# A change to a kernel

A Trainium2 kernel in raw Bass. Each change is traced through the code before it is run; then its result is given, and at the end why.

## The inputs

The reference program's inputs, by name, type and shape:

~~~text
x: float32 [8, 512, 512]
ctx_1024: float32 [8, 120, 512]
mask_Bx1xSxS2_ik1: int32 [8, 1, 512, 120]
L0_xattn_wq: float32 [512, 512]
L0_xattn_bq: float32 [512]
L0_xattn_wk: float32 [512, 512]
L0_xattn_bk: float32 [512]
L0_xattn_wv: float32 [512, 512]
L0_xattn_bv: float32 [512]
L0_xattn_wo: float32 [512, 512]
L0_xattn_bo: float32 [512]
L0_ffn_w1: float32 [2048, 512]
L0_ffn_b1: float32 [2048]
L0_ffn_w2: float32 [512, 2048]
L0_ffn_b2: float32 [512]
~~~

## The kernel

This version passes the check below.

~~~python
from contextlib import ExitStack
import concourse.bass as bass
from concourse import mybir
ALU = mybir.AluOpType
ACT = mybir.ActivationFunctionType
F32 = mybir.dt.float32
F32R = mybir.dt.float32r
BF16 = mybir.dt.bfloat16
I32 = mybir.dt.int32
AX_X = mybir.AxisListType.X
P = 128
LN_EPS = 1e-5
RMS_EPS = 1e-5
QUANT_FLOOR = 1e-5
QMAX = 127.0
MASKED_SCORE = 1e-9
MAGIC = 12582912.0
def xattn_bitffn_kernel(nc, x, ctx_in, mask, wq, bq, wk, bk, wv, bv, wo, bo, w1, b1, w2, b2, out):
    NB, S, D = x.shape
    S2 = ctx_in.shape[1]
    F = w1.shape[0]
    HD = 32
    HG = P // HD
    G = D // P
    T = S // P
    KD = D // P
    KF = F // P
    U = G * T
    CH = 512
    FC = F // CH
    GK = HG * S2
    SCALE = float(HD) ** -0.5
    assert S == CH and D == CH and GK <= CH and T == G and FC == 4 and KF == 16
    with ExitStack() as stack:
        def sb(name, shape, dt=F32):
            return stack.enter_context(nc.sbuf_tensor(name, shape, dt))
        def psum(name, shape, dt=F32):
            return stack.enter_context(nc.psum_tensor(name, shape, dt))
        def sem(name):
            return stack.enter_context(nc.semaphore(name))
        ident = sb("ident", [P, P])
        ident_b = sb("ident_b", [P, P], BF16)
        neg_half = sb("neg_half", [P, T])
        masked_c = sb("masked_c", [P, 1])
        bq_col = sb("bq_col", [P, G])
        bk_col = sb("bk_col", [P, G])
        bv_col = sb("bv_col", [P, G])
        bo_row = sb("bo_row", [P, D])
        b1_row = sb("b1_row", [P, F])
        b2_row = sb("b2_row", [P, D])
        wq_h = sb("wq_h", [P, KD, D], F32R)
        wq_l = sb("wq_l", [P, KD, D], F32R)
        wo_h = sb("wo_h", [P, KD, D], F32R)
        wo_l = sb("wo_l", [P, KD, D], F32R)
        wk_s = sb("wk_s", [P, KD, D])
        wv_s = sb("wv_s", [P, KD, D])
        w1T = sb("w1T", [P, KD, F], BF16)
        w2T = sb("w2T", [P, KF, D], BF16)
        w_abs = sb("w_abs", [P, 2, 4])
        w_mean = sb("w_mean", [P, 2])
        w_inv = sb("w_inv", [P, 2])
        w_deq = sb("w_deq", [P, 2])
        hid = sb("hid", [P, 2, F])
        probT = sb("probT", [P, 2, HG, S])
        x2 = sb("x2", [P, T, D])
        xn = sb("xn", [P, T, D])
        xnT_h = sb("xnT_h", [P, KD, S], F32R)
        xnT_l = sb("xnT_l", [P, KD, S], F32R)
        kblk = sb("kblk", [P, G, HG, S2])
        v_s = sb("v_s", [S2, D])
        hidden_key = sb("hidden_key", [P, T, S2], I32)
        qT = sb("qT", [P, G, S])
        ctx_s = qT[0:S2, G - 1]
        prob = sb("prob", [P, 4, GK])
        ctxT = prob[:, 2].rearrange("p (k c) -> p k c", k=KD)
        oT_h = sb("oT_h", [P, G, S], F32R)
        oT_l = sb("oT_l", [P, G, S], F32R)
        nmax = sb("nmax", [P, 4, HG])
        psums = sb("psums", [P, 4, HG])
        pinv = sb("pinv", [P, 4, HG])
        neg_one = sb("neg_one", [P, HG])
        bn1 = sb("bn1", [P, T, 6])
        mv1 = sb("mv1", [P, T, 2])
        veps1 = sb("veps1", [P, T])
        rstd1 = sb("rstd1", [P, T])
        bn2 = sb("bn2", [P, T, 6])
        mv2 = sb("mv2", [P, T, 2])
        ln2 = sb("ln2", [P, 6, T])
        y = sb("y", [P, T, D])
        yq = sb("yq", [P, 4, T])
        y_deq = sb("y_deq", [P, T])
        q_x = sb("q_x", [P, T, D], BF16)
        q_xT = sb("q_xT", [P, KD, P], BF16)
        hs = sb("hs", [P, 7, T])
        h_deq = sb("h_deq", [P, T])
        q_h = sb("q_h", [P, F], BF16)
        q_hT = sb("q_hT", [P, KF, P], BF16)
        ones = q_hT[:, 0:2].rearrange("p k q -> p (k q)").bitcast(F32)
        ps_s = [psum(f"ps_s{i}", [P, CH]) for i in range(3)]
        ps_t = [psum(f"ps_t{i}", [P, CH]) for i in range(2)]
        ps_a = psum("ps_a", [P, CH])
        ps_f = [psum(f"ps_f{i}", [P, CH]) for i in range(2)]
        names = """wq_in wk_in wv_in wo_in piece0_in piece1_in wq_high wq_split wo_high wo_split bias_in bias_col_in x_loaded res_loaded ctx_loaded mask_loaded out0 out1 out2 out3
            consts_pool consts_dve waits_over bias_ready
            w_abs_done w_sum_full w_clipped w_magic wT_full wT_evac w_stats kblk_zero xT_low oT_low
            ln1_part ln1_stats ln1_veps ln1_rstd xn_ready xres_ready hidden_ready
            kv_full ctx_evac k_evac v_evac pt_full pt_evac qo_full qo_evac
            sc_full sc_masked sc_max exp_done inv_ready prob_ready
            wo_full x2_ready ln2_part ln2_stats ln2_math
            y_ready y_abs y_scales y_magic qx_ready x2b2_ready
            f_full f_evac gelu_done sq_done h_abs h_rms h_scales h_magic qh_ready""".split()
        s = {n: sem(n) for n in names}
        per = dict(x_loaded=16, res_loaded=16, ctx_loaded=16, mask_loaded=16, out0=16, out1=16, out2=16, out3=16,
                   ln1_part=T, ln1_stats=T, ln1_veps=1, ln1_rstd=1, xn_ready=T, xres_ready=T, hidden_ready=1,
                   kv_full=3, ctx_evac=1, k_evac=1, v_evac=1, pt_full=KD + U, pt_evac=KD + U, qo_full=2 * G, qo_evac=2 * G, xT_low=KD, oT_low=G,
                   sc_full=U, sc_masked=U, sc_max=U, exp_done=U, inv_ready=U, prob_ready=U,
                   wo_full=T, x2_ready=T, ln2_part=T, ln2_stats=T, ln2_math=7,
                   y_ready=T, y_abs=T, y_scales=6, y_magic=T, qx_ready=T, x2b2_ready=T,
                   f_full=8 * T, f_evac=8 * T, gelu_done=T, sq_done=T, h_abs=T, h_rms=2 * T, h_scales=4 * T,
                   h_magic=T, qh_ready=T)
        credit = dict(f_evac=2, qh_ready=2)
        def wait(eng, name, batch, k):
            v = batch * per[name] + (k + credit.get(name, 0))
            if not isinstance(v, int) or v > 0:
                eng.wait_ge(s[name], v)
        def wait_apart(eng, name, batch, k):
            v = batch * per[name] + (k + credit.get(name, 0))
            if isinstance(v, int):
                eng.wait_ge(s[name], v)
            else:
                eng.wait_ge(s[name], v).then_inc(s["waits_over"], 1)
        LAG = 3
        QO = [("q", 0), ("q", 1), ("q", 2), ("o", 0), ("q", 3), ("o", 1), ("o", 2), ("o", 3)]
        FU = []
        for t in range(T + 1):
            if t < T:
                FU += [("xT", t, 0)] + [("z", t, c) for c in range(FC)]
            if t > 0:
                FU += [("hT", t - 1, 0), ("hT", t - 1, 1), ("y", t - 1, 0)]
        x_v = x.rearrange("b (t p) d -> b p t d", p=P)
        w1_v = w1.rearrange("(j c p) d -> j p c d", p=P, c=KF // 4)
        w2_v = w2.rearrange("(j p) f -> j p f", p=P)
        WP = 4
        mask_v = mask.rearrange("b o (t p) k -> (b o) p t k", p=P)
        out_v = out.rearrange("b (t p) d -> b t p d", p=P)
        block = stack.enter_context(nc.Block())
        @block.sync
        def _(sp):
            sp.dma_start(xn[:], x_v[0]).then_inc(s["x_loaded"], 16)
            sp.dma_start(ctx_s, ctx_in[0]).then_inc(s["ctx_loaded"], 16)
            sp.dma_start(y[:], wq.rearrange("(k p) n -> p k n", p=P)).then_inc(s["wq_in"], 16)
            for v, dst in ((bq, bq_col), (bk, bk_col), (bv, bv_col)):
                sp.dma_start(dst[:], v.rearrange("(g p) -> p g", p=P), allow_slow_non_contiguous=True
                             ).then_inc(s["bias_col_in"], 16)
            for name, w, dst in (("wk_in", wk, wk_s), ("wv_in", wv, wv_s)):
                sp.dma_start(dst[:], w.rearrange("(k p) n -> p k n", p=P)).then_inc(s[name], 16)
            sp.dma_start(hidden_key[:], mask_v[0]).then_inc(s["mask_loaded"], 16)
            def load_piece(n):
                if 2 <= n < 2 * WP + 2:
                    sp.wait_ge(s["w_abs_done"], n - 1)
                elif n >= 2:
                    sp.wait_ge(s["wT_full"], 4 * (n - 2 * WP - 1))
                m, j = divmod(n % (2 * WP), WP)
                if m == 0:
                    dst, src = hid[:, n % 2].rearrange("p (c d) -> p c d", d=D), w1_v[j]
                else:
                    dst, src = hid[:, n % 2], w2_v[j]
                sp.dma_start(dst, src).then_inc(s[f"piece{n % 2}_in"], 16)
            load_piece(0)
            load_piece(1)
            sp.wait_ge(s["wq_split"], 1)
            sp.dma_start(y[:], wo.rearrange("(k p) n -> p k n", p=P)).then_inc(s["wo_in"], 16)
            for v, dst in ((bo, bo_row), (b1, b1_row), (b2, b2_row)):
                sp.dma_start(dst[:], v.rearrange("(a d) -> a d", a=1).to_broadcast([P, v.shape[0]])
                             ).then_inc(s["bias_in"], 16)
            sp.dma_start(x2[:], x_v[0]).then_inc(s["res_loaded"], 16)
            def prefetch(a):
                wait(sp, "pt_full", a, KD)
                sp.dma_start(xn[:], x_v[bass.ds(a + 1, 1)].rearrange("a p t d -> (a p) t d")
                             ).then_inc(s["x_loaded"], 16)
            def prefetch_ctx_and_mask(a):
                wait(sp, "sc_full", a, U)
                sp.dma_start(ctx_s, ctx_in[bass.ds(a + 1, 1)].rearrange("a k d -> (a k) d")
                             ).then_inc(s["ctx_loaded"], 16)
                wait(sp, "sc_masked", a, U)
                sp.dma_start(hidden_key[:], mask_v[bass.ds(a + 1, 1)].rearrange("a p t k -> (a p) t k")
                             ).then_inc(s["mask_loaded"], 16)
            def prefetch_residual(a):
                wait(sp, "x2b2_ready", a, T)
                sp.dma_start(x2[:], x_v[bass.ds(a + 1, 1)].rearrange("a p t d -> (a p) t d")
                             ).then_inc(s["res_loaded"], 16)
            def store(b, tiles):
                for t in tiles:
                    wait(sp, "f_evac", b, FU.index(("y", t, 0)) + 1)
                    sp.dma_start(out_v[bass.ds(b, 1), t].rearrange("a p d -> (a p) d"), y[:, t]
                                 ).then_inc(s[f"out{t}"], 16)
            for n in range(2, 2 * WP):
                load_piece(n)
            prefetch(0)
            for n in range(2 * WP, 4 * WP):
                load_piece(n)
            prefetch_ctx_and_mask(0)
            with sp.Fori(0, NB - 2) as b:
                prefetch_residual(b)
                prefetch(b + 1)
                store(b, range(T - 1))
                prefetch_ctx_and_mask(b + 1)
                store(b, (T - 1,))
            prefetch_residual(NB - 2)
            store(NB - 2, range(T))
            store(NB - 1, range(T))
            for t in range(T):
                wait(sp, f"out{t}", NB - 1, 16)
        @block.tensor
        def _(pe):
            def sum_weights():
                pe.wait_ge(s["w_abs_done"], 2 * WP)
                nc.tensor.matmul(ps_f[0][:, 0:2 * WP], ones, w_abs[:].rearrange("p m j -> p (m j)"),
                                 start=True, stop=True).then_inc(s["w_sum_full"], 1)
            def transpose_piece(n):
                m, j = divmod(n, WP)
                pe.wait_ge(s["w_magic"], n + 1)
                for q in range(4):
                    i = 4 * n + q
                    if i >= 2:
                        pe.wait_ge(s["wT_evac"], i - 1)
                    else:
                        pe.wait_ge(s["w_stats"], 1)
                    for c in range(4):
                        col = c * D + q * P if m == 0 else (4 * q + c) * P
                        last = nc.tensor.transpose(ps_f[i % 2][:, c * P:(c + 1) * P], hid[:, n % 2, col:col + P],
                                                   ident[:])
                    last.then_inc(s["wT_full"], 1)
            def product3(bank, k, kinds, last_k):
                for i, (a, b) in enumerate(kinds):
                    last = nc.tensor.matmul(bank, a, b, start=(k == 0 and i == 0), stop=(last_k and i == 2))
                return last
            def f_bank(b, use):
                n = FU.index(use)
                wait(pe, "f_evac", b, n - 1)
                return ps_f[n % 2]
            def ffn_xT(b, t):
                wait(pe, "qx_ready", b, t + 1)
                bank = f_bank(b, ("xT", t, 0))[:].bitcast(BF16)
                for k in range(KD):
                    last = nc.tensor.transpose(bank[:, k * P:(k + 1) * P], q_x[:, t, k * P:(k + 1) * P], ident_b[:])
                last.then_inc(s["f_full"], 1)
            def ffn_up(b, t):
                wait(pe, "f_evac", b, FU.index(("xT", t, 0)) + 1)
                for c in range(FC):
                    bank = f_bank(b, ("z", t, c))
                    for k in range(KD):
                        last = nc.tensor.matmul(bank[:], q_xT[:, k], w1T[:, k, c * CH:(c + 1) * CH],
                                                start=(k == 0), stop=(k == KD - 1))
                    last.then_inc(s["f_full"], 1)
            def ffn_hT(b, t):
                wait(pe, "qh_ready", b, t + 1)
                for j in range(2):
                    bank = f_bank(b, ("hT", t, j))[:].bitcast(BF16)
                    for i in range(8):
                        f = 8 * j + i
                        last = nc.tensor.transpose(bank[:, i * P:(i + 1) * P], q_h[:, f * P:(f + 1) * P],
                                                   ident_b[:])
                    last.then_inc(s["f_full"], 1)
            def ffn_down(b, t):
                wait(pe, "f_evac", b, FU.index(("hT", t, 1)) + 1)
                bank = f_bank(b, ("y", t, 0))
                for f in range(KF):
                    last = nc.tensor.matmul(bank[:], q_hT[:, f], w2T[:, f], start=(f == 0), stop=(f == KF - 1))
                last.then_inc(s["f_full"], 1)
            def ffn_piece(b, u):
                t, piece = divmod(u, 4)
                if piece == 0:
                    ffn_xT(b, t)
                elif piece == 1:
                    ffn_up(b, t)
                elif t > 0 and piece == 2:
                    ffn_hT(b, t - 1)
                elif t > 0:
                    ffn_down(b, t - 1)
            def a_bank_free(a, n):
                wait(pe, "qo_evac", a, n)
                what, g = QO[n - 1]
                if what == "o":
                    wait(pe, "oT_low", a if n >= 1 else a - 1, g + 1)
            def project_q(a, g):
                n = QO.index(("q", g))
                a_bank_free(a, n)
                if g == 0:
                    wait(pe, "xT_low", a, KD)
                for k in range(KD):
                    wh, wl = wq_h[:, k, g * P:(g + 1) * P], wq_l[:, k, g * P:(g + 1) * P]
                    last = product3(ps_a[:], k, ((wh, xnT_h[:, k]), (wh, xnT_l[:, k]), (wl, xnT_h[:, k])),
                                    k == KD - 1)
                last.then_inc(s["qo_full"], 1)
            def transpose_xn(a, blocks):
                wait(pe, "xn_ready", a, T)
                for k in blocks:
                    wait(pe, "pt_evac", a, k - 1)
                    if k >= 2:
                        wait(pe, "xT_low", a, k - 1)
                    for t in range(T):
                        last = nc.tensor.transpose(ps_t[k % 2][:, t * P:(t + 1) * P], xn[:, t, k * P:(k + 1) * P],
                                                   ident[:])
                    last.then_inc(s["pt_full"], 1)
            def before_units(a, first):
                wait(pe, "ctx_loaded", a, 16)
                wait(pe, "x2_ready", a - 1, 2)
                for k in range(KD):
                    last = nc.tensor.transpose(ps_s[2][:, k * S2:(k + 1) * S2], ctx_s[:, k * P:(k + 1) * P],
                                               ident[0:S2, 0:S2])
                last.then_inc(s["kv_full"], 1)
                if first:
                    pe.wait_ge(s["wq_split"], 1)
                project_q(a, 0)
                wait(pe, "ctx_evac", a, 1)
                wait(pe, "x2_ready", a - 1, T)
                if first:
                    pe.wait_ge(s["wk_in"], 16)
                    pe.wait_ge(s["wv_in"], 16)
                for g in range(G):
                    for k in range(KD):
                        last = nc.tensor.matmul(ps_s[0][:, g * S2:(g + 1) * S2], wk_s[:, k, g * P:(g + 1) * P],
                                                ctxT[:, k], start=(k == 0), stop=(k == KD - 1))
                last.then_inc(s["kv_full"], 1)
                for k in range(KD):
                    last = nc.tensor.matmul(ps_s[1][0:S2, :], ctxT[:, k], wv_s[:, k], start=(k == 0),
                                            stop=(k == KD - 1))
                last.then_inc(s["kv_full"], 1)
            def scores(a, u):
                g, t = divmod(u, T)
                if u == 0:
                    wait(pe, "k_evac", a, 1)
                elif u == 1:
                    wait(pe, "v_evac", a, 1)
                elif u >= 3:
                    wait(pe, "exp_done", a, u - 2)
                if t == 0:
                    wait(pe, "qo_evac", a, QO.index(("q", g)) + 1)
                nc.tensor.matmul(ps_s[u % 3][:, 0:GK], qT[:, g, t * P:(t + 1) * P], kblk[:, g],
                                 start=True, stop=True).then_inc(s["sc_full"], 1)
            def transpose_probs(a, u):
                n = KD + u
                wait(pe, "prob_ready", a, u + 1)
                wait(pe, "pt_evac", a, n - 1)
                if u < 2:
                    wait(pe, "xT_low", a, KD)
                for i in range(HG):
                    last = nc.tensor.transpose(ps_t[n % 2][0:S2, i * P:(i + 1) * P],
                                               prob[:, u % 4, i * S2:(i + 1) * S2], ident[:])
                last.then_inc(s["pt_full"], 1)
            def attend(a, g):
                n = QO.index(("o", g))
                a_bank_free(a, n)
                wait(pe, "pt_evac", a, KD + T * (g + 1))
                for i in range(HG):
                    h = g * HG + i
                    last = nc.tensor.matmul(ps_a[i * HD:(i + 1) * HD, :], v_s[:, h * HD:(h + 1) * HD],
                                            probT[0:S2, g % 2, i], start=True, stop=True)
                last.then_inc(s["qo_full"], 1)
            def project_out(a, tiles, first):
                if tiles[0] == 0:
                    wait(pe, "oT_low", a, G)
                    if first:
                        pe.wait_ge(s["wo_split"], 1)
                for t in tiles:
                    if t < 3:
                        wait(pe, "exp_done", a, U - 2 + t)
                    else:
                        wait(pe, "x2_ready", a, t - 2)
                    for k in range(KD):
                        oh, ol = oT_h[:, k, t * P:(t + 1) * P], oT_l[:, k, t * P:(t + 1) * P]
                        last = product3(ps_s[(t + 1) % 3][:], k, ((oh, wo_h[:, k]), (oh, wo_l[:, k]), (ol, wo_h[:, k])),
                                        k == KD - 1)
                    last.then_inc(s["wo_full"], 1)
            def step(b, attention=True, ffn=True, first=False, more=True):
                a = b + 1
                if attention:
                    before_units(a, first)
                for u in range(U):
                    g, t = divmod(u, T)
                    if attention:
                        scores(a, u)
                    if ffn:
                        ffn_piece(b, u)
                    if first and u == U // 2:
                        sum_weights()
                    if first and u > U // 2:
                        transpose_piece(u - U // 2 - 1)
                    if attention:
                        if t == 0 and g + 1 < G:
                            project_q(a, g + 1)
                        if u >= LAG:
                            transpose_probs(a, u - LAG)
                        if t == 3 and g > 0:
                            attend(a, g - 1)
                if first:
                    transpose_piece(2 * WP - 1)
                if attention:
                    for u in range(U - LAG, U):
                        transpose_probs(a, u)
                    if more:
                        transpose_xn(a + 1, (0, 1))
                    attend(a, G - 1)
                    if more:
                        transpose_xn(a + 1, (2, 3))
                if ffn:
                    ffn_hT(b, T - 1)
                if attention:
                    project_out(a, (0,), first)
                if ffn:
                    ffn_down(b, T - 1)
                if attention:
                    project_out(a, (1, 2, 3), first)
            pe.wait_ge(s["consts_pool"], 2)
            pe.wait_ge(s["consts_dve"], 1)
            transpose_xn(0, range(KD))
            step(-1, ffn=False, first=True)
            with pe.Fori(0, NB - 2) as b:
                step(b)
            step(NB - 2, more=False)
            step(NB - 1, attention=False)
        @block.scalar
        def _(act):
            def evac_pt(a, n):
                wait(act, "pt_full", a, n + 1)
                if n < KD:
                    nc.scalar.copy(xnT_h[:, n], ps_t[n % 2][:]).then_inc(s["pt_evac"], 1)
                else:
                    g, t = divmod(n - KD, T)
                    nc.scalar.copy(probT[0:S2, g % 2, :, t * P:(t + 1) * P],
                                   ps_t[n % 2][0:S2, :].rearrange("p (h q) -> p h q", h=HG)
                                   ).then_inc(s["pt_evac"], 1)
            def evac_qo(a, what, g):
                n = QO.index((what, g))
                wait(act, "qo_full", a, n + 1)
                if what == "q":
                    nc.scalar.activation(qT[:, g], ps_a[:], ACT.Identity, bias=bq_col[:, g:g + 1],
                                         scale=SCALE).then_inc(s["qo_evac"], 1)
                else:
                    nc.scalar.activation(oT_h[:, g], ps_a[:], ACT.Identity, bias=bv_col[:, g:g + 1]
                                         ).then_inc(s["qo_evac"], 1)
            def evac_ctx(a):
                wait(act, "kv_full", a, 1)
                nc.scalar.copy(ctxT, ps_s[2][:, 0:KD * S2].rearrange("p (k c) -> p k c", k=KD)
                               ).then_inc(s["ctx_evac"], 1)
            def evac_v(a):
                wait(act, "kv_full", a, 3)
                nc.scalar.copy(v_s[:], ps_s[1][0:S2, :]).then_inc(s["v_evac"], 1)
            def exps(a, u):
                wait(act, "sc_max", a, u + 1)
                for i in range(HG):
                    last = nc.scalar.activation(prob[:, u % 4, i * S2:(i + 1) * S2],
                                                ps_s[u % 3][:, i * S2:(i + 1) * S2], ACT.Exp,
                                                bias=nmax[:, u % 4, i:i + 1], accum_out=psums[:, u % 4, i:i + 1])
                last.then_inc(s["exp_done"], 1)
            def gelu(b, t):
                wait(act, "f_evac", b, FU.index(("z", t, FC - 1)) + 1)
                nc.scalar.activation(hid[:, t % 2], hid[:, t % 2], ACT.Gelu).then_inc(s["gelu_done"], 1)
            def square_h(b, t):
                wait(act, "gelu_done", b, t + 1)
                if t > 0:
                    wait(act, "f_full", b, FU.index(("hT", t - 1, 1)) + 1)
                nc.scalar.activation(q_h[:], hid[:, t % 2], ACT.Square, accum_out=hs[:, 0, t:t + 1]
                                     ).then_inc(s["sq_done"], 1)
            def sum_abs(n):
                act.wait_ge(s[f"piece{n % 2}_in"], 16 * (n // 2 + 1))
                if n:
                    act.wait_ge(s["w_abs_done"], n)
                m, j = divmod(n, WP)
                nc.scalar.activation(q_h[:], hid[:, n % 2], ACT.Abs, accum_out=w_abs[:, m, j:j + 1]
                                     ).then_inc(s["w_abs_done"], 1)
            def evac_piece(n):
                m, j = divmod(n, WP)
                for q in range(4):
                    i = 4 * n + q
                    act.wait_ge(s["wT_full"], i + 1)
                    if m == 0:
                        dst, src = w1T[:, q, j * CH:(j + 1) * CH], ps_f[i % 2][:]
                    else:
                        dst = w2T[:, 4 * q:4 * q + 4, j * P:(j + 1) * P]
                        src = ps_f[i % 2][:].rearrange("p (c d) -> p c d", c=4)
                    nc.scalar.activation(dst, src, ACT.Copy, bias=-MAGIC).then_inc(s["wT_evac"], 1)
            def step(b, attention=True, ffn=True, more=True, first=False):
                a = b + 1
                if attention:
                    evac_ctx(a)
                    evac_qo(a, "q", 0)
                    evac_v(a)
                for u in range(U):
                    g, t = divmod(u, T)
                    if attention:
                        exps(a, u)
                    if ffn and t == 2:
                        gelu(b, g)
                    if ffn and t == 3:
                        square_h(b, g)
                    if first and u < U // 2:
                        sum_abs(u)
                    if first and u == U // 2:
                        act.wait_ge(s["wo_in"], 16)
                        nc.scalar.copy(wo_h[:], y[:]).then_inc(s["wo_high"], 1)
                    if first and u > U // 2:
                        evac_piece(u - U // 2 - 1)
                    if attention:
                        if t == 0 and g + 1 < G:
                            evac_qo(a, "q", g + 1)
                        if u >= LAG:
                            evac_pt(a, KD + u - LAG)
                        if t == 3 and g > 0:
                            evac_qo(a, "o", g - 1)
                if first:
                    evac_piece(2 * WP - 1)
                if attention:
                    for u in range(U - LAG, U):
                        evac_pt(a, KD + u)
                    if more:
                        evac_pt(a + 1, 0)
                        evac_pt(a + 1, 1)
                    evac_qo(a, "o", G - 1)
                    if more:
                        evac_pt(a + 1, 2)
                        evac_pt(a + 1, 3)
            for k in range(KD):
                evac_pt(0, k)
            act.wait_ge(s["wq_in"], 16)
            nc.scalar.copy(wq_h[:], y[:]).then_inc(s["wq_high"], 1)
            act.wait_ge(s["bias_ready"], 1)
            step(-1, ffn=False, first=True)
            with act.Fori(0, NB - 2) as b:
                step(b)
            step(NB - 2, more=False)
            step(NB - 1, attention=False)
        @block.vector
        def _(dve):
            v = nc.vector
            def weight_scales():
                dve.wait_ge(s["w_sum_full"], 1)
                v.tensor_reduce(out=w_mean[:], in_=ps_f[0][:, 0:2 * WP].rearrange("p (m j) -> p m j", m=2), op=ALU.add,
                                axis=AX_X).then_inc(s["w_stats"], 1)
                dve.wait_ge(s["w_stats"], 1)
                v.tensor_scalar(w_mean[:], w_mean[:], 1.0 / (D * F), QUANT_FLOOR, ALU.mult, ALU.max
                                ).then_inc(s["w_stats"], 1)
                dve.wait_ge(s["w_stats"], 2)
                v.reciprocal(w_inv[:], w_mean[:]).then_inc(s["w_stats"], 1)
                v.tensor_scalar(w_deq[:], w_mean[:], 1.0 / QMAX, None, ALU.mult).then_inc(s["w_stats"], 1)
                dve.wait_ge(s["w_stats"], 4)
            def quantize_piece(n):
                m = n // WP
                dve.wait_ge(s[f"piece{n % 2}_in"], 16 * (WP + n // 2 + 1))
                v.tensor_scalar(hid[:, n % 2], hid[:, n % 2], w_inv[:, m:m + 1], 1.0, ALU.mult, ALU.min
                                ).then_inc(s["w_clipped"], 1)
                dve.wait_ge(s["w_clipped"], n + 1)
                v.tensor_scalar(hid[:, n % 2], hid[:, n % 2], -1.0, MAGIC, ALU.max, ALU.add).then_inc(s["w_magic"], 1)
            def xT_low(a, k):
                wait(dve, "pt_evac", a, k + 1)
                v.tensor_tensor(xnT_l[:, k], ps_t[k % 2][:], xnT_h[:, k].bitcast(F32), ALU.subtract
                                ).then_inc(s["xT_low"], 1)
            def oT_low(a, g):
                n = QO.index(("o", g))
                wait(dve, "qo_evac", a, n + 1)
                v.scalar_tensor_tensor(oT_l[:, g], ps_a[:], bv_col[:, g:g + 1], oT_h[:, g].bitcast(F32),
                                       ALU.add, ALU.subtract).then_inc(s["oT_low"], 1)
            def ln1_stats(a, t):
                if t == 0:
                    wait(dve, "x_loaded", a, 16)
                v.bn_stats(out=bn1[:, t], in_=xn[:, t]).then_inc(s["ln1_part"], 1)
                wait_apart(dve, "ln1_part", a, t + 1)
                v.bn_aggr(out=mv1[:, t], in_=bn1[:, t]).then_inc(s["ln1_stats"], 1)
            def ln1_apply(a, t):
                wait(dve, "ln1_rstd", a, 1)
                v.tensor_scalar(xn[:, t], xn[:, t], mv1[:, t, 0:1], rstd1[:, t:t + 1], ALU.subtract, ALU.mult
                                ).then_inc(s["xn_ready"], 1)
            def hide(a):
                wait(dve, "mask_loaded", a, 16)
                v.tensor_scalar(hidden_key[:], hidden_key[:], 0.0, None, ALU.is_equal).then_inc(s["hidden_ready"], 1)
            def evac_k(a):
                wait(dve, "kv_full", a, 2)
                for i in range(HG):
                    r = slice(i * HD, (i + 1) * HD)
                    last = v.tensor_tensor(kblk[r, :, i], ps_s[0][r, 0:G * S2].rearrange("p (g c) -> p g c", g=G),
                                           bk_col[r].unsqueeze(2).to_broadcast([HD, G, S2]), ALU.add)
                last.then_inc(s["k_evac"], 1)
            def softmax_max(a, u):
                g, t = divmod(u, T)
                sc = ps_s[u % 3][:, 0:GK].rearrange("p (h c) -> p h c", h=HG)
                if u == 0:
                    wait(dve, "hidden_ready", a, 1)
                wait_apart(dve, "sc_full", a, u + 1)
                v.copy_predicated(sc, hidden_key[:, t].unsqueeze(1).to_broadcast([P, HG, S2]),
                                  masked_c[:].unsqueeze(2).to_broadcast([P, HG, S2])).then_inc(s["sc_masked"], 1)
                wait(dve, "sc_masked", a, u + 1)
                v.tensor_reduce(out=nmax[:, u % 4], in_=sc, op=ALU.max, axis=AX_X, negate=True
                                ).then_inc(s["sc_max"], 1)
            def residual(a, t):
                wait(dve, "wo_full", a, t + 1)
                wait(dve, "xres_ready", a, t + 1)
                v.tensor_tensor(x2[:, t], ps_s[(t + 1) % 3][:], x2[:, t], ALU.add).then_inc(s["x2_ready"], 1)
                wait(dve, "x2_ready", a, t + 1)
                v.bn_stats(out=bn2[:, t], in_=x2[:, t]).then_inc(s["ln2_part"], 1)
                wait_apart(dve, "ln2_part", a, t + 1)
                v.bn_aggr(out=mv2[:, t], in_=bn2[:, t]).then_inc(s["ln2_stats"], 1)
                wait(dve, f"out{t}", a - 1, 16)
                wait_apart(dve, "ln2_stats", a, t + 1)
                v.tensor_scalar(y[:, t], x2[:, t], mv2[:, t, 0:1], None, ALU.subtract).then_inc(s["y_ready"], 1)
                wait(dve, "y_ready", a, t + 1)
                v.tensor_reduce(out=yq[:, 0, t:t + 1], in_=y[:, t], op=ALU.max, axis=AX_X,
                                apply_absolute_value=True).then_inc(s["y_abs"], 1)
            def x_scales(b):
                wait(dve, "y_abs", b, T)
                wait(dve, "ln2_math", b, 7)
                v.tensor_tensor(yq[:, 1], yq[:, 0], ln2[:, 5], ALU.mult).then_inc(s["y_scales"], 1)
                wait(dve, "y_scales", b, 1)
                v.tensor_scalar(yq[:, 1], yq[:, 1], QUANT_FLOOR, None, ALU.max).then_inc(s["y_scales"], 1)
                wait(dve, "y_scales", b, 2)
                v.reciprocal(yq[:, 2], yq[:, 1]).then_inc(s["y_scales"], 1)
                v.tensor_scalar(y_deq[:], yq[:, 1], w_deq[:, 0:1], None, ALU.mult).then_inc(s["y_scales"], 1)
                wait(dve, "y_scales", b, 4)
                v.tensor_tensor(yq[:, 3], yq[:, 2], ln2[:, 5], ALU.mult).then_inc(s["y_scales"], 1)
                wait(dve, "y_scales", b, 5)
                v.tensor_scalar(yq[:, 3], yq[:, 3], QMAX, None, ALU.mult).then_inc(s["y_scales"], 1)
            def quantize_x(b, tiles):
                wait(dve, "y_scales", b, 6)
                for t in tiles:
                    v.tensor_scalar(y[:, t], y[:, t], yq[:, 3, t:t + 1], MAGIC, ALU.mult, ALU.add
                                    ).then_inc(s["y_magic"], 1)
            def f_bank(b, use):
                n = FU.index(use)
                wait(dve, "f_full", b, n + 1)
                return ps_f[n % 2]
            def evac_xT(b, t):
                bank = f_bank(b, ("xT", t, 0))[:].bitcast(BF16)
                v.tensor_copy(q_xT[:], bank[:, 0:KD * P].rearrange("p (k q) -> p k q", k=KD)
                              ).then_inc(s["f_evac"], 1)
            def evac_up(b, t):
                wait(dve, "qh_ready", b, t - 1)
                for c in range(FC):
                    bank = f_bank(b, ("z", t, c))
                    v.scalar_tensor_tensor(hid[:, t % 2, c * CH:(c + 1) * CH], bank[:], y_deq[:, t:t + 1],
                                           b1_row[:, c * CH:(c + 1) * CH], ALU.mult, ALU.add
                                           ).then_inc(s["f_evac"], 1)
            def abs_h(b, t):
                wait(dve, "gelu_done", b, t + 1)
                v.tensor_reduce(out=hs[:, 3, t:t + 1], in_=hid[:, t % 2], op=ALU.max, axis=AX_X,
                                apply_absolute_value=True).then_inc(s["h_abs"], 1)
            def quantize_h(b, t):
                wait(dve, "h_abs", b, t + 1)
                wait(dve, "h_rms", b, 2 * t + 2)
                v.tensor_scalar(hs[:, 4, t:t + 1], hs[:, 3, t:t + 1], hs[:, 2, t:t + 1], QUANT_FLOOR, ALU.mult, ALU.max
                                ).then_inc(s["h_scales"], 1)
                wait(dve, "h_scales", b, 4 * t + 1)
                v.reciprocal(hs[:, 5, t:t + 1], hs[:, 4, t:t + 1]).then_inc(s["h_scales"], 1)
                v.tensor_scalar(h_deq[:, t:t + 1], hs[:, 4, t:t + 1], w_deq[:, 1:2], None, ALU.mult
                                ).then_inc(s["h_scales"], 1)
                wait(dve, "h_scales", b, 4 * t + 3)
                v.tensor_scalar(hs[:, 6, t:t + 1], hs[:, 5, t:t + 1], hs[:, 2, t:t + 1], QMAX, ALU.mult, ALU.mult
                                ).then_inc(s["h_scales"], 1)
                wait(dve, "h_scales", b, 4 * t + 4)
                wait(dve, "sq_done", b, t + 1)
                v.tensor_scalar(hid[:, t % 2], hid[:, t % 2], hs[:, 6, t:t + 1], MAGIC, ALU.mult, ALU.add
                                ).then_inc(s["h_magic"], 1)
            def evac_hT(b, t):
                for j in range(2):
                    bank = f_bank(b, ("hT", t, j))[:].bitcast(BF16)
                    v.tensor_copy(q_hT[:, 8 * j:8 * j + 8], bank.rearrange("p (k q) -> p k q", k=8)
                                  ).then_inc(s["f_evac"], 1)
            def evac_down(b, t):
                bank = f_bank(b, ("y", t, 0))
                wait(dve, "x2b2_ready", b, t + 1)
                v.scalar_tensor_tensor(y[:, t], bank[:], h_deq[:, t:t + 1], y[:, t], ALU.mult, ALU.add
                                       ).then_inc(s["f_evac"], 1)
            def ffn_piece(b, u):
                t, piece = divmod(u, 4)
                if piece == 0:
                    evac_xT(b, t)
                    if t > 0:
                        quantize_h(b, t - 1)
                elif piece == 1:
                    evac_up(b, t)
                elif piece == 2 and t > 0:
                    evac_hT(b, t - 1)
                elif piece == 3:
                    abs_h(b, t)
                    if t > 0:
                        evac_down(b, t - 1)
            def step(b, attention=True, ffn=True, next_ln=True, first=False):
                a = b + 1
                if attention:
                    hide(a)
                if ffn:
                    x_scales(b)
                if attention:
                    evac_k(a)
                if ffn:
                    quantize_x(b, (0,))
                for u in range(U):
                    if attention:
                        softmax_max(a, u)
                    if ffn and u == 0:
                        quantize_x(b, range(1, T))
                    if ffn:
                        ffn_piece(b, u)
                    if attention and u % T == 3 and u > T:
                        oT_low(a, u // T - 1)
                    if attention and next_ln and 8 <= u < 12:
                        ln1_stats(a + 1, u - 8)
                    if attention and next_ln and 12 <= u < 16:
                        ln1_apply(a + 1, u - 12)
                    if first and u == U // 2:
                        dve.wait_ge(s["wo_high"], 1)
                        v.tensor_tensor(wo_l[:], y[:], wo_h[:].bitcast(F32), ALU.subtract).then_inc(s["wo_split"], 1)
                        weight_scales()
                    if first and u >= U // 2:
                        quantize_piece(u - U // 2)
                if ffn:
                    quantize_h(b, T - 1)
                if attention:
                    if next_ln:
                        xT_low(a + 1, 0)
                        xT_low(a + 1, 1)
                    oT_low(a, G - 1)
                    if next_ln:
                        xT_low(a + 1, 2)
                        xT_low(a + 1, 3)
                if ffn:
                    evac_hT(b, T - 1)
                if attention:
                    residual(a, 0)
                if ffn:
                    evac_down(b, T - 1)
                if attention:
                    for t in range(1, T):
                        residual(a, t)
            v.memset(ones, 1.0).then_inc(s["consts_dve"], 1)
            v.memset(masked_c[:], MASKED_SCORE).then_inc(s["f_evac"], credit["f_evac"])
            v.memset(kblk[:], 0.0).then_inc(s["kblk_zero"], 1)
            for t in range(T):
                ln1_stats(0, t)
            for t in range(T):
                ln1_apply(0, t)
            for k in range(KD):
                xT_low(0, k)
            dve.wait_ge(s["bias_col_in"], 48)
            v.tensor_scalar(bq_col[:], bq_col[:], SCALE, None, ALU.mult).then_inc(s["bias_ready"], 1)
            dve.wait_ge(s["wq_high"], 1)
            v.tensor_tensor(wq_l[:], y[:], wq_h[:].bitcast(F32), ALU.subtract).then_inc(s["wq_split"], 1)
            dve.wait_ge(s["kblk_zero"], 1)
            step(-1, ffn=False, first=True)
            dve.wait_ge(s["bias_in"], 48)
            with dve.Fori(0, NB - 2) as b:
                step(b)
            step(NB - 2, next_ln=False)
            step(NB - 1, attention=False)
        @block.gpsimd
        def _(pool):
            gp = nc.gpsimd
            def ln1_math(a):
                wait_apart(pool, "ln1_stats", a, T)
                gp.tensor_scalar(veps1[:], mv1[:, :, 1], LN_EPS, 1.0, ALU.add, ALU.mult).then_inc(s["ln1_veps"], 1)
                wait(pool, "ln1_veps", a, 1)
                gp.tensor_tensor(rstd1[:], veps1[:], neg_half[:], ALU.pow).then_inc(s["ln1_rstd"], 1)
            def add_bo(a, t):
                wait(pool, "res_loaded", a, 16)
                gp.tensor_tensor(x2[:, t], x2[:, t], bo_row[:], ALU.add).then_inc(s["xres_ready"], 1)
            def ln2_math(b):
                wait_apart(pool, "ln2_stats", b, T)
                gp.tensor_scalar(ln2[:, 0], mv2[:, :, 1], LN_EPS, 1.0, ALU.add, ALU.mult).then_inc(s["ln2_math"], 1)
                wait(pool, "ln2_math", b, 1)
                gp.tensor_tensor(ln2[:, 1], ln2[:, 0], neg_half[:], ALU.pow).then_inc(s["ln2_math"], 1)
                wait(pool, "ln2_math", b, 2)
                gp.tensor_tensor(ln2[:, 2], mv2[:, :, 1], ln2[:, 1], ALU.mult).then_inc(s["ln2_math"], 1)
                wait(pool, "ln2_math", b, 3)
                gp.tensor_tensor(ln2[:, 3], ln2[:, 2], ln2[:, 1], ALU.mult).then_inc(s["ln2_math"], 1)
                wait_apart(pool, "ln2_math", b, 4)
                gp.tensor_scalar(ln2[:, 3], ln2[:, 3], RMS_EPS, 1.0, ALU.add, ALU.mult).then_inc(s["ln2_math"], 1)
                wait(pool, "ln2_math", b, 5)
                gp.tensor_tensor(ln2[:, 4], ln2[:, 3], neg_half[:], ALU.pow).then_inc(s["ln2_math"], 1)
                wait(pool, "ln2_math", b, 6)
                gp.tensor_tensor(ln2[:, 5], ln2[:, 4], ln2[:, 1], ALU.mult).then_inc(s["ln2_math"], 1)
            def round_x(b, t):
                wait_apart(pool, "y_magic", b, t + 1)
                gp.tensor_scalar(q_x[:, t], y[:, t], 1.0, -MAGIC, ALU.mult, ALU.add).then_inc(s["qx_ready"], 1)
            def add_b2(b, t):
                wait(pool, "qx_ready", b, t + 1)
                gp.tensor_tensor(y[:, t], x2[:, t], b2_row[:], ALU.add).then_inc(s["x2b2_ready"], 1)
            def normalize(a, u):
                wait(pool, "exp_done", a, u + 1)
                gp.tensor_tensor(pinv[:, u % 4], psums[:, u % 4], neg_one[:], ALU.pow).then_inc(s["inv_ready"], 1)
                wait(pool, "inv_ready", a, u + 1)
                pr = prob[:, u % 4].rearrange("p (h c) -> p h c", h=HG)
                gp.tensor_tensor(pr, pr, pinv[:, u % 4].unsqueeze(2).to_broadcast([P, HG, S2]), ALU.mult
                                 ).then_inc(s["prob_ready"], 1)
            def rms_h(b, t):
                wait_apart(pool, "sq_done", b, t + 1)
                gp.tensor_scalar(hs[:, 1, t:t + 1], hs[:, 0, t:t + 1], 1.0 / F, RMS_EPS, ALU.mult, ALU.add
                                 ).then_inc(s["h_rms"], 1)
                wait(pool, "h_rms", b, 2 * t + 1)
                gp.tensor_tensor(hs[:, 2, t:t + 1], hs[:, 1, t:t + 1], neg_half[:, 0:1], ALU.pow
                                 ).then_inc(s["h_rms"], 1)
            def round_h(b, t):
                wait_apart(pool, "h_magic", b, t + 1)
                gp.tensor_scalar(q_h[:], hid[:, t % 2], 1.0, -MAGIC, ALU.mult, ALU.add
                                 ).then_inc(s["qh_ready"], 1)
            def step(b, attention=True, ffn=True, next_ln=True):
                a = b + 1
                if ffn:
                    ln2_math(b)
                    for t in range(T):
                        round_x(b, t)
                for u in range(U):
                    g, t = divmod(u, T)
                    if attention and next_ln and u == 11:
                        ln1_math(a + 1)
                    if attention:
                        normalize(a, u)
                    if ffn and t == 3:
                        rms_h(b, g)
                    if ffn and t == 0 and g > 0:
                        round_h(b, g - 1)
                    if ffn and u < T:
                        add_b2(b, u)
                    if attention and 12 <= u:
                        add_bo(a, u - 12)
                if ffn:
                    round_h(b, T - 1)
            gp.memset(ident[:], 0.0).then_inc(s["consts_pool"], 1)
            pool.wait_ge(s["consts_pool"], 1)
            gp.affine_select(out=ident[:], in_=ident[:], compare_op=ALU.not_equal, fill=1.0, base=0,
                             pattern=[[-1, P]], channel_multiplier=1).then_inc(s["consts_pool"], 1)
            pool.wait_ge(s["consts_pool"], 2)
            gp.tensor_copy(ident_b[:], ident[:]).then_inc(s["consts_pool"], 1)
            gp.memset(neg_half[:], -0.5).then_inc(s["consts_pool"], 1)
            gp.memset(neg_one[:], -1.0).then_inc(s["consts_pool"], 1)
            gp.memset(hs[:, 6], 0.0).then_inc(s["qh_ready"], credit["qh_ready"])
            pool.wait_ge(s["consts_pool"], 5)
            ln1_math(0)
            pool.wait_ge(s["bias_in"], 48)
            step(-1, ffn=False)
            with pool.Fori(0, NB - 2) as b:
                step(b)
            step(NB - 2, next_ln=False)
            step(NB - 1, attention=False)
_INS = ['x', 'ctx_1024', 'mask_Bx1xSxS2_ik1', 'L0_xattn_wq', 'L0_xattn_bq', 'L0_xattn_wk', 'L0_xattn_bk',
        'L0_xattn_wv', 'L0_xattn_bv', 'L0_xattn_wo', 'L0_xattn_bo', 'L0_ffn_w1', 'L0_ffn_b1', 'L0_ffn_w2', 'L0_ffn_b2']
_OUTS = [((8, 512, 512), 'float32')]
def kernel(**inputs):
    import numpy as _np
    import concourse.bacc as _bacc
    from concourse import mybir as _mybir
    from concourse.bass_utils import run_bass_kernel_spmd as _run
    nc = _bacc.Bacc("TRN2", target_bir_lowering=False, num_devices=1, dynamic_dma_scratch_size=1024)
    arrays, args = {}, []
    for name in _INS:
        a = _np.ascontiguousarray(inputs[name])
        arrays[f"in_{name}_dram"] = a
        args.append(nc.dram_tensor(f"in_{name}_dram", a.shape, _mybir.dt.from_np(a.dtype), kind="ExternalInput").ap())
    for i, (shape, dtype) in enumerate(_OUTS):
        dt = _mybir.dt.from_np(_np.dtype(dtype))
        args.append(nc.dram_tensor(f"out_{i}_dram", shape, dt, kind="ExternalOutput").ap())
    xattn_bitffn_kernel(nc, *args)
    r = _run(nc, [arrays], core_ids=[0])
    return r.results[0]["out_0_dram"]
~~~

## The check

Each version is built for the chip and then run in the instruction-level simulator with its race detector on. The run must end, and the outputs must be finite and agree with the reference within bounds. A version can fail by a data race, a semaphore race, a deadlock, NaN or inf, wrong values, a read of memory that it has not written, or a refusal by the build. The simulator fills memory that was never written with NaN and refuses most reads of bytes that still belong to an earlier tile.

## Change 1, to the kernel above

~~~diff
--- before.py
+++ after.py
@@ -390,10 +390,10 @@
                     if attention:
                         if t == 0 and g + 1 < G:
                             project_q(a, g + 1)
+                        if t == 3 and g > 0:
+                            attend(a, g - 1)
                         if u >= LAG:
                             transpose_probs(a, u - LAG)
-                        if t == 3 and g > 0:
-                            attend(a, g - 1)
                 if first:
                     transpose_piece(2 * WP - 1)
                 if attention:
@@ -493,6 +493,8 @@
                         exps(a, u)
                     if ffn and t == 2:
                         gelu(b, g)
+                    if attention and t == 3 and g > 0:
+                        evac_qo(a, "o", g - 1)
                     if ffn and t == 3:
                         square_h(b, g)
                     if first and u < U // 2:
@@ -507,8 +509,6 @@
                             evac_qo(a, "q", g + 1)
                         if u >= LAG:
                             evac_pt(a, KD + u - LAG)
-                        if t == 3 and g > 0:
-                            evac_qo(a, "o", g - 1)
                 if first:
                     evac_piece(2 * WP - 1)
                 if attention:
~~~

### Trace

1. The hunks in order.
 - PE `step`: at t = 3, g > 0 (u = 7, 11, 15), `attend(a, g - 1)` moves ahead of `transpose_probs(a, u - LAG)`. It touches ps_a, probT, ps_t, `qo_full`, `pt_full`, `pt_evac`.
 - ACT `step`, addition: `evac_qo(a, "o", g - 1)` is placed after `gelu` and ahead of `square_h`, `sum_abs`, the `wo_h` copy and `evac_piece`. It touches ps_a, oT_h, `qo_full`, `qo_evac`.
 - ACT `step`, removal: the same call goes from after `evac_pt(a, KD + u - LAG)`. No wait is lost, because the waits sit inside `evac_qo`.

2. PE hunk: does `attend` now run before its probabilities are there? It keeps `wait(pe, "pt_evac", a, KD + T * (g + 1))`.
 - At u = 7, `attend(a, 0)` needs 4 + 4 = 8, which means units 0..3. Unit 3 was transposed at u = 6 and ACT evacuates it at u = 6.
 - At u = 11 the value is 12 (units 4..7, the last transposed at u = 10). At u = 15 it is 16 (units 8..11, the last at u = 14).
 The skipped transpose is of unit 4, 8 or 12, which the attend does not read. Closed by that wait.

3. probT reuse: could group g + 1 overwrite the half that `attend(a, g - 1)` reads? Unit 8 (group 2, half 0) is evacuated at ACT u = 11. Attend 0's `qo_full` was awaited by ACT at u = 7, before it. The move only makes the reader earlier, so the WAR order holds.

4. ps_a order: `QO` is q0 q1 q2 o0 q3 o1 o2 o3. PE issues q1 at u = 0, q2 at 4, o0 at 7, q3 at 8, o1 at 11, o2 at 15. ACT evacuates in the same sequence. `a_bank_free` waits for `qo_evac` n and for `oT_low` after an "o", so bank and count agree.

5. Steady step, u = 7: does `evac_qo` before `square_h(b, 1)` make a cycle?
 - PE runs `scores(7)`, `ffn_down(b, 0)`, then `attend(a, 0)`.
 - `ffn_down` needs the hT evacuations, made by DVE at u = 6. Their chain runs back through `qh_ready`, `h_magic` and `sq_done` of tile 0, squared at ACT u = 3, where g = 0 adds no `evac_qo`.
 At u = 11 and 15 the same chain reaches the squares of ACT u = 7 and 11, already issued. No cycle in the FFN path.

6. First step, u = 7: ACT now has `evac_qo(o, 0)` then `sum_abs(7)`. PE reaches `sum_weights`, which needs `w_abs_done` 8, only at u = 8, after the attend. That place closes too.

7. First step, u = 11, the new neighbour `evac_piece(2)`. PE order here is `scores(11)`, `transpose_piece(2)` (u - 8 - 1 = 2), then `attend(a, 1)`. Does `transpose_piece(2)` finish without ACT's help from u = 11?
 - It loops i = 4 * 2 + q = 8, 9, 10, 11, with `pe.wait_ge(s["wT_evac"], i - 1)`: 7, 8, 9, 10.
 - ACT's `evac_piece(0)` at u = 9 and `evac_piece(1)` at u = 10 bring `wT_evac` to 8 altogether. So i = 8 and i = 9 go ahead, and i = 10 needs 9.
 - The ninth increment comes only from `nc.scalar.activation(dst, src, ACT.Copy, bias=-MAGIC).then_inc(s["wT_evac"], 1)` in `evac_piece(2)`, q = 0.

8. ACT at u = 11 after the change: `exps(a, 11)`, then `evac_qo(a, "o", 1)`, then `evac_piece(2)`. `evac_qo` has n = 5 and a = 0, so it waits for `qo_full` ≥ 6. The five before are q0, q1, q2, o0, q3; the sixth is `attend(a, 1)`, behind `transpose_piece(2)` in PE's stream. PE holds at `wT_evac` ≥ 9, and ACT holds at `qo_full` ≥ 6 before it could supply that.

9. Can anything else break the pair? `wT_evac` is incremented in `evac_piece` alone, and `qo_full` in `project_q` and `attend` alone, all on these two engines. The Trainium skill's TensorE page limits PE's reordering to pulling LDWEIGHTS forward; MATMULs stay in program order, so `attend` cannot pass the waiting transpose. Before the change ACT evacuated the piece first, which opened the PE wait. The cycle is real and does not depend on timing. At u = 15 `transpose_piece(6)` and `evac_piece(6)` would form the same cycle.

10. The PE move and the steady loop are ordered. The prologue step(-1), with `first=True`, stops at u = 11: PE waits for ACT's weight evacuation while ACT waits for PE's attend. No earlier race or illegal operand appears. The forecast is a deadlock on every schedule.

Verdict before the run: it deadlocks (chance of passing: 2 in 100).

### Result

The version deadlocked.

~~~text
DeadlockException: Deadlock detected!
simulate(): machine quiescent with 58 timeline(s) still parked — deadlock:
  core 0 I-2448: parked on SemWait { wait: SyncWait { sync_type: semaphore, id: 147, ant_name: Some("qo_full"), wait_mode: sem_ge_imm, wait_value: Some(6), wait_reg: None }, receive_overhead_ns: 8 }
  core 0 I-3137: parked on SemWait { wait: SyncWait { sync_type: semaphore, id: 148, ant_name: Some("qo_evac"), wait_mode: sem_ge_imm, wait_value: Some(6), wait_reg: None }, receive_overhead_ns: 7 }
[cut]
~~~

## Trying a fix

Step 8 found it: `qo_full` ≥ 6 (I-2448) is ACT's `evac_qo(a, "o", 1)`. `qo_evac` ≥ 6 (I-3137) is likely DVE's dependent `oT_low(a, 1)`; PE's `wT_evac` wait is likely in the cut part. `evac_piece` must precede the early `evac_qo`, also at u = 15.

~~~diff
--- before.py
+++ after.py
@@ -494,4 +494,6 @@
                     if ffn and t == 2:
                         gelu(b, g)
+                    if first and u > U // 2:
+                        evac_piece(u - U // 2 - 1)
                     if attention and t == 3 and g > 0:
                         evac_qo(a, "o", g - 1)
@@ -503,6 +505,4 @@
                         act.wait_ge(s["wo_in"], 16)
                         nc.scalar.copy(wo_h[:], y[:]).then_inc(s["wo_high"], 1)
-                    if first and u > U // 2:
-                        evac_piece(u - U // 2 - 1)
                     if attention:
                         if t == 0 and g + 1 < G:
~~~

At u = 11 and 15 ACT now drains the piece before it waits for `qo_full`, matching PE's `transpose_piece`, `attend`, `transpose_probs`. Both moves of the change stay. No count or buffer changes: pieces 2 and 6 were quantized by DVE at u = 10 and 14. The remaining risk is the steady loop, which the deadlock hid, with `evac_qo` ahead of `square_h`; its waits trace back to earlier units, so a pass is expected. Chance of passing: 94 in 100.

The patched version passed the check.

The run confirms that the prologue ends with PE's move in place and `evac_qo` still ahead of `square_h`; the patched version was not run on a chip. The patch cures the fault and gives up the early `evac_qo` only against `evac_piece`. That `evac_piece` "must precede" holds for PE's present order, `transpose_piece` before `attend`. The owner of I-3137 and PE's unprinted wait are marked guesses.

## Why change 1 failed

A wait holds its engine's whole stream, so no engine may wait for work that sits behind a wait on its own later work. The rule comes from the code. ACT's old order, `evac_piece` before `evac_qo`, matched PE's `transpose_piece` before `attend` and protected both. The Trainium skill's TensorE page keeps MATMULs in program order and ACT strictly FIFO, so a chip would hang too (not run).

The trace in hindsight. The forecast was right, and steps 7 and 8 decided it. Step 9 recounts correctly which calls raise `wT_evac` and `qo_full`. Its second site also holds: `evac_piece(0)` to `evac_piece(5)` give 24, and i = 26 needs 25. The patched version has neither cycle.

The passing run keeps the PE move of steps 2 and 3, and still has `evac_qo` before `square_h`, so the doubts closed there and in step 5 are borne out in the simulator.

To carry over. When a waiting call is moved earlier in one engine's stream, list the increments it now stands ahead of, and check in the prologue variant too whether the engine it waits for needs one of them first. Here count `wT_evac` against `i - 1` beside `qo_full`.
